# A change to a kernel

A Trainium2 kernel in Tile for eight cores. Each change is traced through the code before it is run; then its result is given, and at the end why.

## The inputs

From the reference program:

~~~python
kernel_name = 'mk_early_fusion_d1_tok_img256_r4_0d6dc0'
~~~

The reference program's inputs, by name, type and shape, before any split over the cores:

~~~text
x: bfloat16 [2, 64, 128, 64]
txt: bfloat16 [2, 128, 64]
L0_tok_W: bfloat16 [64, 1152]
L0_attn_W_qkv: bfloat16 [64, 192]
L0_attn_b_qkv: bfloat16 [192]
L0_attn_W_out: bfloat16 [64, 64]
L0_attn_b_out: bfloat16 [64]
L0_ffn_ln1_w: bfloat16 [64]
L0_ffn_ln2_w: bfloat16 [64]
L0_ffn_wq: bfloat16 [64, 64]
L0_ffn_wk: bfloat16 [32, 64]
L0_ffn_wv: bfloat16 [32, 64]
L0_ffn_wo: bfloat16 [64, 64]
L0_ffn_router_w: bfloat16 [8, 64]
L0_ffn_w1: bfloat16 [8, 170, 64]
L0_ffn_w2: bfloat16 [8, 64, 170]
L0_ffn_w3: bfloat16 [8, 170, 64]
~~~

## The kernel

This version passes the check below. Parts that the changes do not touch are left out, as marked.

~~~python
import numpy as np
import ml_dtypes
from concourse import mybir
import concourse.bass as bass
BF = mybir.dt.bfloat16
F32 = mybir.dt.float32
FR = mybir.dt.float32r
H16 = mybir.dt.float16
I32 = mybir.dt.int32
ET = mybir.EngineType
ALU = mybir.AluOpType
ACTF = mybir.ActivationFunctionType
AX = mybir.AxisListType
GROUPS = [list(range(8))]
NE, HID = 8, 170
ROUNDS = [[0, 2], [1, 3, 7], [4, 5, 6, 8]]
def input_shard_spec():
    return {}
def _width(kb):
    return 144 - 16 * kb
def _tables():
    bf = ml_dtypes.bfloat16
# ... lines 23 to 26 left out
    for a in range(7):
        for h in range(2):
            for p in range(8):
                t = 8 * h + p
                for f in range(9):
                    cb[a * 18 + f, h, p, a] = np.cos(2 * np.pi * f * t / 16) / 4
                    if 0 < f < 8:
                        cb[a * 18 + 9 + f, h, p, a] = -np.sin(2 * np.pi * f * t / 16) / 4
    k = np.cos(np.pi * np.arange(4) / 8)
    fac = 1 + np.arange(20000) / 20000
    v = (fac[:, None] * k / 4).astype(np.float32)
    fac = float(fac[np.argmin(np.abs(v.astype(np.float16).astype(np.float32) / v - 1).max(axis=1))])
    cb *= fac
    cs = cb[:, 1].sum(axis=1)
    t0 = np.concatenate([cb.reshape(128, 112), cs.reshape(128, 7)], axis=1).astype(np.float16)
    zs = np.zeros((128, 64), np.float32)
    for j in range(2):
        zs[32 * j + 16, 32 * j:32 * j + 32] = 1
    sv = np.zeros((128, 16), np.float32)
    for p in range(128):
        if p % 64 >= 48:
            sv[p, p % 64 - 48] = 1
    t1 = np.concatenate([ident, pm, pm, zs, sv], axis=1).astype(bf)
    gs = np.zeros((8, 4, 128), np.float32)
    for j in range(4):
        gs[2 * j + 1, j, 0:64] = 1
        gs[2 * j, j, 64:128] = 1
    t2 = gs.reshape(8, 512).astype(bf)
    k = np.arange(1152)
    kpos = (128 * (k // 128) + 16 * ((k % 16) // 2) + 2 * ((k % 128) // 16) + k % 2).astype(np.float32).reshape(1, 1152)
    pc = np.zeros((8, 128, 120), np.float32)
    inv = 1.0 / 10000.0 ** (np.arange(0, 16, 2, dtype=np.float32) / 16)
    for i in range(8):
        for t in range(3):
# ... lines 61 to 83 left out
PAIRS = [(0, 2), (4, 6), (1, 3), (5, 7)]
def kernel(tc, ins, outs):
    nc = tc.nc
    V, S, T, G, SY = nc.vector, nc.scalar, nc.tensor, nc.gpsimd, nc.sync
# ... lines 88 to 95 left out
    pid_s = SY.partition_id()
    pid_a = S.partition_id()
    pid_g = G.partition_id()
    MAN = {ET.PE, ET.Activation, ET.DVE}
    redo, redo2 = tc.alloc_semaphore("redo"), tc.alloc_semaphore("redo2")
    with tc.sbuf_pool(name="sb", bufs=1) as sb:
        def tile(name, shape, dt=BF):
            return sb.tile(shape, dt, name=name)
        EP5 = tile("EP5", [128, 1], F32)
        EP6 = tile("EP6", [128, 1], F32)
        EP11 = tile("EP11", [128, 1], F32)
        SHIFT = tile("SHIFT", [128, 1], F32)
        EP38 = tile("EP38", [128, 1], F32)
        Wn = tile("Wn", [126, 9, 64])
        Wl = tile("Wl", [18, 64])
        TB0 = tile("TB0", [128, 119], H16)
        TB1 = tile("TB1", [128, 336])
        GS = tile("GS", [8, 512])
        MK = tile("MK", [128, 9, 128], F32)
        PC = tile("PC", [128, 120], F32)
        X = tile("X", [128, 2, 16, 64])
        XL = tile("XL", [128, 2, 64])
        TX = tile("TX", [32, 64])
        Wqkv = tile("Wqkv", [64, 192])
        Wout = tile("Wout", [64, 64])
        BQ = tile("BQ", [128, 192])
        BV = tile("BV", [64, 1])
        BO = tile("BO", [64, 1])
        LN = tile("LN", [128, 2])
        WQ3 = tile("WQ3", [128, 64])
        WO = tile("WO", [64, 64])
        RW = tile("RW", [8, 64])
        WA = tile("WA", [128, 8, 2, 64])
        WB = tile("WB", [64, 8, 2, 64])
        W2 = tile("W2", [64, 8, 192])
        WS = tile("WS", [128, 2, 64])
        HT = tile("HT", [128, 3, 128], F32)
        QC = tile("QC", [64, 2, 32])
        YNC = tile("YNC", [64, 2, 2, 128], H16)
        RK = tile("RK", [128, 3, 2, 4, 16], H16)
        RQ = tile("RQ", [128, 3, 2, 2, 4, 16], H16)
        VA = tile("VA", [128, 2, 9, 96], FR)
        ONE = tile("ONE", [128, 1])
        WOP = tile("WOP", [64, 2, 2, 32])
        OUT = tile("OUT", [128, 128])
        OUTC = tile("OUTC", [16, 128])
        PL1 = tile("PL1", [64, 2, 66])
        IDR = tile("IDR", [128, 128], FR)
        IDH = tile("IDH", [128, 128], H16)
        IDF = tile("IDF", [128, 128], F32)
        IDD = tile("IDD", [128, 64], F32)
        ZS = tile("ZS", [64, 64], FR)
        KQ = tile("KQ", [128, 2], F32)
        RHS1 = tile("RHS1", [128, 320], F32)
        RHS2 = tile("RHS2", [64, 192], F32)
        CVO = tile("CVO", [64, 1], F32)
        BQF = tile("BQF", [128, 192], F32)
        WO2 = tile("WO2", [64, 2, 64])
        RWT = tile("RWT", [64, 8], F32)
        W13 = tile("W13", [128, 8, 192])
        W2A = tile("W2A", [128, 8, 64])
        W2B = tile("W2B", [128, 4, 64])
        with tc.manual_schedule(engines=MAN | {ET.SP}):
            G.memset(EP5[:], 1e-5)
            G.memset(EP6[:], 1e-6)
            G.memset(EP11[:], 1e-11)
            G.memset(SHIFT[:], -4.0)
            G.memset(EP38[:], 1.2e-38)
            W = ins["L0_tok_W"]
            x2 = x.rearrange("b c t v -> c b t v")
            SY.dma_start(out=Wn[:], in_=W[0:63, :].rearrange("(g a) (f c) -> (a f) g c", a=7, f=18))
            SY.dma_start(out=Wl[:], in_=W[63:64, :].rearrange("a (f c) -> (a f) c", f=18))
            S.dma_start(out=TB0[:], in_=t0_d[:, :])
            S.dma_start(out=PC[:], in_=pc_d[bass.ds(pid_a, 1), :, :].rearrange("a p f -> (a p) f"))
            SY.dma_start(out=X[0:64], in_=x2[:, :, bass.ds(pid_s * 16, 16), :])
            S.dma_start(out=X[64:128, :, 0:8, :], in_=x2[:, :, bass.ds(pid_a * 16 + 8, 8), :])
            halo = 16 * ((pid_g + 1) % 8)
            G.dma_start(out=X[64:128, :, 8:16, :], in_=x2[:, :, bass.ds(halo, 8), :])
            S.preload_act_table_set("natural_log_exp_and_others")
            SY.dma_start(out=TB1[:], in_=t1_d[:, :])
            G.dma_start(out=Wqkv[:], in_=ins["L0_attn_W_qkv"][:, :])
            tv = txt.rearrange("b (t i u) c -> b t i u c", i=8, u=2)
            SY.dma_start(out=TX[:], in_=tv[:, :, bass.ds(pid_s, 1), :, :].rearrange("b t i u c -> b t (i u) c"))
            SY.dma_start(out=XL[64:128], in_=x2[:, :, 127, :])
            G.dma_start(out=Wout[:], in_=ins["L0_attn_W_out"][:, :])
            G.dma_start(out=BQ[:], in_=ins["L0_attn_b_qkv"][:].unsqueeze(0).to_broadcast([128, 192]))
# ... lines 182 to 219 left out
            G.tensor_copy(PdF[:], Pd)
            G.memset(W2[:, :, 170:192], 0.0)
            G.dma_start(out=W2[:, :, 0:170], in_=ins["L0_ffn_w2"].rearrange("e c h -> c e h"))
            G.memset(RK[:], 0.0)
            G.memset(RQ[:], 0.0)
            G.memset(KQ[:], 0.0)
            G.memset(WOP[:], 0.0)
            G.tensor_copy(WOP[:, :, :, 0:16], WO[:].rearrange("p (g a d) -> p a g d", a=2, g=2))
            G.tensor_copy(ZS[:], TB1[0:64, 256:320])
            pp_cm = tc.psum_pool(name="p1", bufs=1)
            pp = pp_cm.__enter__()
            def pa(shape, dt=F32, tag="a", bufs=3):
                return pp.tile(shape, dt, tag=tag, bufs=bufs, name=tag)
            WP = pa([128, 8, 64])
            WSP = pa([128, 64])
            for h in range(2):
                for g in range(9):
# ... lines 237 to 241 left out
            WE = tile("WE", [128, 8, 2, 64])
            S.activation(WE[:, :, 0, :], WP[:], ACTF.Copy, scale=unscale)
            V.scalar_tensor_tensor(WE[:, 0:4, 1, :], in0=WP[:, 0:4], scalar=unscale, in1=WE[:, 0:4, 0, :], op0=ALU.mult, op1=ALU.subtract)
            V.scalar_tensor_tensor(WE[:, 4:8, 1, :], in0=WP[:, 4:8], scalar=unscale, in1=WE[:, 4:8, 0, :], op0=ALU.mult, op1=ALU.subtract)
# ... lines 246 to 248 left out
            HP = [pa([128, 128]), pa([128, 128])]
            def tokens(n, p0, p1):
                for p in range(p0, p1):
                    T.matmul(HP[n][:], lhsT=WE[:, p].rearrange("q a o -> q (a o)"), rhs=X[:, :, 8 * n + p, :], start=p == 0, stop=n == 0 and p == 7)
# ... lines 253 to 268 left out
            TXP = pa([64, 32], BF, tag="w", bufs=2)
# ... lines 270 to 285 left out
            PS1 = [pp.tile([128, 320], F32, tag="tri", bufs=3, name="PS1") for t in range(3)]
# ... lines 287 to 298 left out
            lnf = tile("lnf", [128, 2], F32)
# ... lines 300 to 303 left out
            WQT = tile("WQT", [64, 128], F32)
# ... lines 305 to 310 left out
            T.matmul(w_ps5[:], lhsT=PdF[:, 0:64], rhs=WQT[:], start=True, stop=True)
            S.copy(RHS2[:, 0:128], w_ps5[:])
            G.tensor_copy(RHS2[:, 128:192], RHS1[0:64, 256:320])
            for b in range(1):
                wo_ps = pa([64, 2, 64], BF, tag="w", bufs=2)
                for a in range(2):
                    T.transpose(wo_ps[:, a, :], WOP[:, a].rearrange("p g d -> p (g d)"), id64)
                S.copy(WO2[:], wo_ps[:])
            rw_ps = pa([64, 8], BF, tag="w", bufs=2)
            T.transpose(rw_ps[:], RW[:], ident[0:8, 0:8])
            S.activation(RWT[:], rw_ps[:], ACTF.Copy, scale=lnf[0:64, 1:2])
            def expert_weights(e2):
                wp = pa([128, 2, 192], BF, tag="w", bufs=2)
                for k in range(2):
                    e = 2 * e2 + k
                    T.transpose(wp[:, k, 0:128], WA[:, e].rearrange("p a c -> p (a c)"), ident)
                    T.transpose(wp[:, k, 128:192], WB[:, e].rearrange("p a c -> p (a c)"), id64)
                S.activation(W13[:, 2 * e2:2 * e2 + 2, :], wp[:], ACTF.Copy, scale=lnf[:, 1:2])
            expert_weights(0)
            QKV = tile("QKV", [128, 3, 192], H16)
            S2t = tile("S2t", [128, 3, 2, 64])
# ... lines 332 to 336 left out
            rk4 = tile("rk4", [128, 5], F32)
            V.tensor_scalar(rk4[:, 0:3], sums[:, :, 1], 1e-7, None, op0=ALU.add)
            V.reciprocal(rk4[:, 0:3], rk4[:, 0:3])
            V.tensor_tensor(rk4[:, 3:5], rk4[:, 2:3].to_broadcast([128, 2]), PC[:, 114:116], op=ALU.mult)
# ... lines 341 to 347 left out
            BB = tile("BB", [128, 3, 64], F32)
# ... lines 349 to 352 left out
            KV = [KVa, KVb]
# ... lines 354 to 359 left out
            for t in range(2):
                for b in range(2):
                    sl = slice(64 * b, 64 * b + 64)
                    T.matmul(KV[b][:, 64:65], lhsT=K2s[sl, t, :], rhs=ONE[sl], start=False, stop=False, skip_group_check=True)
            for b in range(2):
                T.matmul(KV[b][:, 64:65], lhsT=K2s[0:32, 2 + b, :], rhs=ONE[0:32], start=False, stop=True, skip_group_check=True)
            V.tensor_copy(PL1[:, 0, 0:65], KVa[:, 0:65])
            S.copy(PL1[:, 1, 0:65], KVb[:, 0:65])
            EV1 = tile("EV1", [64, 8, 132])
            with tc.collective(replica_groups=GROUPS, shared_outs=[EV1[:]], sems=1) as cc:
                (s1,) = cc.sems
                n = cc.remote_dma_broadcast_einops(EV1[:], PL1[:].rearrange("p a f -> p (a f)"), remote_sem=s1, repeat="R p f -> S p R f")
                cc.wait_inc(s1, n, acquire=[EV1[:]])
            expert_weights(1)
            H1P = [pa([64, 160]), pa([64, 128])]
            h1 = [H1P[0][:, 0:128], H1P[1][:], H1P[0][:, 128:160]]
            for t in range(3):
                m = 128 if t < 2 else 32
                T.matmul(h1[t], lhsT=IDD[:], rhs=HT[:, t, 0:m], start=t < 2, stop=False, skip_group_check=True)
                T.matmul(h1[t], lhsT=BB[:, t, :], rhs=IDF[:, 0:m], start=False, stop=False, skip_group_check=True)
            for t in range(3):
                V.scalar_tensor_tensor(S2t[:, t, 0, :], in0=QKV[:, t, 0:64], scalar=1.0, in1=QKV[:, t, 0:64], op0=ALU.mult, op1=ALU.mult, accum_out=sums[:, t, 0:1])
            q4s = tile("q4s", [128, 3], F32)
            den = tile("den", [128, 3], F32)
            for t in range(3):
                S.activation(sqj[:], S2t[:, t, 0, :], ACTF.Square, accum_out=q4s[:, t:t + 1])
            V.tensor_scalar(den[:], sums[:, :, 0], 1e-7, 1e-12, op0=ALU.add, op1=ALU.mult)
            S.activation(q4s[:], q4s[:], ACTF.Ln, bias=EP38[:])
            S.activation(q4s[:], q4s[:], ACTF.Exp, scale=0.5)
            V.tensor_tensor(den[:], q4s[:], den[:], op=ALU.max)
            V.reciprocal(den[:], den[:])
            Q2 = tile("Q2", [128, 3, 64])
            V.tensor_tensor(Q2[:], S2t[:, :, 0, :], den[:].unsqueeze(2).to_broadcast([128, 3, 64]), op=ALU.mult)
            QTP = pa([64, 3, 128], BF)
            for t in range(3):
                T.transpose(QTP[:, t, :], Q2[:, t, :], ident)
            Q2T = tile("Q2T", [64, 3, 128])
            S.copy(Q2T[:], QTP[:])
            for b in range(2):
                S.copy(QC[:, b, 16 * b:16 * b + 16], QTP[:, 2, 16 * b:16 * b + 16])
            M2P = pa([64, 2, 64], tag="w", bufs=2)
            for b in range(2):
                for r in range(8):
# ... lines 403 to 422 left out
            PS2 = [pp.tile([128, 192], F32, tag="tri", bufs=3, name="PS2") for t in range(3)]
            for t in range(3):
                T.matmul(PS2[t][:], lhsT=H1T[:, t, :], rhs=RHS2[:], start=True, stop=True)
            var2 = tile("var2", [128, 3], F32)
            r2 = tile("r2", [128, 3], F32)
            sc = tile("sc", [128, 3], F32)
            for t in range(3):
                S.activation(sqj[:], PS2[t][:, 128:192], ACTF.Square, accum_out=var2[:, t:t + 1])
            S.activation(sc[:], var2[:], ACTF.Ln, bias=EP11[:], scale=1.000001)
            S.activation(sc[:], sc[:], ACTF.Exp, scale=-0.5)
            rot = tile("rot", [128, 3, 6, 2, 2, 8], F32)
            ra = tile("ra", [128, 3, 6, 2, 8], F32)
            for t in range(3):
                V.tensor_tensor(rot[:, t].rearrange("p h s u d -> p h s (u d)"), PS2[t][:, 0:96].rearrange("p (h d) -> p h d", h=6).unsqueeze(2).to_broadcast([128, 6, 2, 16]),
                                PC[:, 32 * t:32 * t + 32].rearrange("p (s d) -> p s d", s=2).unsqueeze(1).to_broadcast([128, 6, 2, 16]), op=ALU.mult)
            for h0, h1_ in ((4, 6), (0, 4)):
# ... lines 439 to 452 left out
            KTP = [pa([128, 160], H16), pa([128, 128], H16)]
# ... lines 454 to 457 left out
            PL2 = tile("PL2", [128, 2, 144], H16)
            def by_query(dst, n):
                return dst[:, :, 0:128].rearrange("p b (v n) -> p n b v", n=2)[:, n]
            def by_batch(src):
                return src.rearrange("p (b v) -> p b v", b=2)
            V.tensor_copy(by_query(PL2, 0), by_batch(KTP[0][:, 0:128]))
# ... lines 464 to 474 left out
            V.tensor_copy(RQv[:, :, :, 0, :], qf[:])
            S.copy(RQv[:, :, :, 1, :], qf[:])
            V.tensor_tensor(RQv[:, :, :, 2, :], qf[:], RQv[:, :, :, 0, :], op=ALU.subtract)
            V.tensor_reduce(n2[:, 0:6], kq2[:, 0:6, :], axis=AX.X, op=ALU.add)
            G.tensor_tensor(kq2[:, 6:18, :], qf[:].rearrange("p t h d -> p (t h) d"), qf[:].rearrange("p t h d -> p (t h) d"), op=ALU.mult)
            V.tensor_reduce(KQ[:, 0:1], n2[:, 0:6], axis=AX.X, op=ALU.max)
            QT = tile("QT", [128, 2, 2, 144], H16)
            RQf = RQ[:].rearrange("p t a g u d -> p t a (g u d)")
            QP = [pa([128, 320], H16), pa([128, 256], H16)]
            for a in range(2):
# ... lines 485 to 487 left out
            for a in range(2):
                V.tensor_copy(by_query(QT[:, :, a, :], 0), by_batch(QP[0][:, 128 * a:128 * a + 128]))
                S.copy(by_query(QT[:, :, a, :], 1), by_batch(QP[1][:, 128 * a:128 * a + 128]))
                V.tensor_copy(QT[:, :, a, 128:144], by_batch(QP[0][:, 256 + 32 * a:288 + 32 * a]))
            S.activation(r2[:], var2[:], ACTF.Ln, bias=EP5[:])
            S.activation(r2[:], r2[:], ACTF.Exp, scale=-0.5)
            EVK = tile("EVK", [128, 8], F32)
            with tc.collective(replica_groups=GROUPS, shared_outs=[EVK[:]], sems=1) as cc:
                (s4,) = cc.sems
                n = cc.remote_dma_broadcast_einops(EVK[:].unsqueeze(2), KQ[:, 0:1], remote_sem=s4, repeat="R p f -> S p R f")
                cc.wait_inc(s4, n, acquire=[EVK[:]])
            hc2 = tile("hc2", [128, 3, 64], F32)
            for t in range(3):
                S.copy(hc2[:, t, :], PS2[t][:, 128:192])
            expert_weights(2)
            expert_weights(3)
            gx = tile("gx", [128, 3, 64], F32)
            w2p = pa([128, 8, 64], BF, tag="w", bufs=2)
            for e in range(8):
                T.transpose(w2p[:, e, :], W2[:, e, 0:128], id64)
            S.copy(W2A[:], w2p[:])
            w2q = pa([128, 4, 64], BF, tag="w", bufs=2)
            for j, (ea, eb) in enumerate(PAIRS):
                T.transpose(w2q[0:64, j, :], W2[:, ea, 128:192], id64)
                T.transpose(w2q[64:128, j, :], W2[:, eb, 128:192], id64)
            S.copy(W2B[:], w2q[:])
            pp_cm.__exit__(None, None, None)
            pp_cm = tc.psum_pool(name="p2", bufs=1)
            pp = pp_cm.__enter__()
            G.memset(VA[:, 0].bitcast(F32), 0.0)
            G.memset(VA[:, 1].bitcast(F32), 0.0)
            G.memset(VA[:, :, :, 16:17].bitcast(F32), 1.0)
            G.memset(VA[:, :, :, 80:81].bitcast(F32), 1.0)
            G.memset(YNC[:], 0.0)
            G.dma_start(out=MK[:].rearrange("p k f -> p (k f)"), in_=kp_d[:, :].to_broadcast([128, 1152]))
            KT = tile("KT", [128, 2, 9, 128], H16)
            def kt_copy(eng, b, k0, k1):
                (eng.copy if eng is S else eng.tensor_copy)(
                    KT[:, b, k0:k1, :].rearrange("p k (r u) -> p k r u", u=16),
                    EV2[:, :, 144 * b + 16 * k0:144 * b + 16 * k1].rearrange("p r (k u) -> p k r u", u=16))
            kt_copy(V, 0, 0, 3)
            kt_copy(S, 0, 3, 6)
            kt_copy(V, 0, 6, 9)
            kt_copy(G, 1, 0, 5)
            kt_copy(G, 1, 5, 9)
            YP = [pp.tile([64, 2, 144], F32, name="YP%d" % b) for b in range(2)]
            SP_, PT, OFF = {}, {}, {}
            def scores(b, rd):
                sp = pp.tile([128, 2, 512], F32, name="sp", tag="sp", bufs=2)
                off, offs = 0, []
                for kb in ROUNDS[rd]:
                    w = _width(kb)
                    for g in range(2):
                        T.matmul(sp[:, g, off:off + 2 * w], lhsT=KT[64 * g:64 * g + 64, b, kb, :],
                                 rhs=QT[64 * g:64 * g + 64, b, :, 16 * kb:144], start=True, stop=True)
                    offs.append(off)
                    off += 2 * w
                SP_[b, rd], OFF[b, rd] = sp, (offs, off)
            def probs(b, rd):
                offs, used = OFF[b, rd]
                pt = sb.tile([128, 2, 512], FR, name="pt", tag="pt", bufs=3)
                S.activation(pt[:, :, 0:used], SP_[b, rd][:, :, 0:used], ACTF.Exp, bias=SHIFT[:])
                for kb, o in zip(ROUNDS[rd], offs):
                    blk = pt[:, :, o:o + 2 * _width(kb)].rearrange("p g (a q) -> p g a q", a=2)[:, :, :, 0:16]
                    V.tensor_tensor(blk, blk, PC[:, 98:114].unsqueeze(1).unsqueeze(1).to_broadcast([128, 2, 2, 16]), op=ALU.mult)
                PT[b, rd] = pt
            def values(b):
                vp = [pp.tile([128, 9, 16], F32, name="vp%d" % g, tag="m", bufs=2) for g in range(2)]
                for kb in range(9):
                    for g in range(2):
                        sl = slice(64 * g, 64 * g + 64)
                        T.matmul(vp[g][:, kb, :], lhsT=KT[sl, b, kb, :], rhs=TB1[sl, 320:336], start=True, stop=True)
                for g in range(2):
                    V.tensor_copy(VA[:, b, :, 64 * g:64 * g + 16], vp[g][:])
            def outputs(b, rd):
                for kb, o in zip(ROUNDS[rd], OFF[b, rd][0]):
                    w = _width(kb)
                    for g in (1, 0):
                        T.matmul(YP[b][0:64 if g else 32, :, 16 * kb:144], lhsT=VA[:, b, kb, 32 * g:32 + 64 * g], rhs=PT[b, rd][:, g, o:o + 2 * w],
                                 start=(kb, g) == (0, 1), stop=(kb, g) == (8, 0), skip_group_check=True)
            YN = tile("YN", [64, 2, 2, 144], H16)
            YS = tile("YS", [64, 2, 2, 144], FR)
            ZR = tile("ZR", [64, 2, 2, 144], F32)
            def normalise(b):
                zp = [pp.tile([64, 144], F32, name="zp%d" % a, tag="m", bufs=2) for a in range(2)]
                for a in range(2):
                    V.tensor_copy(YS[:, b, a, :], YP[b][:, a, :])
                    T.matmul(zp[a][:], lhsT=ZS[:], rhs=YS[:, b, a, :], start=True, stop=True)
                    S.activation(ZR[:, b, a, :], zp[a][:], ACTF.Ln)
                for a in range(2):
                    S.activation(ZR[:, b, a, :], ZR[:, b, a, :], ACTF.Exp, scale=-1.0)
                    V.tensor_tensor(YN[:, b, a, :], YS[:, b, a, :], ZR[:, b, a, :], op=ALU.mult)
            KQ2 = tile("KQ2", [128, 2], F32)
            kqm = tile("kqm", [1, 2], F32)
            safe = tile("safe", [1, 1], I32)
# ... lines 583 to 585 left out
            values(0)
            for k in range(6):
                probs(*order[k])
                if k == 0:
                    for t in range(3):
                        V.tensor_scalar(gx[:, t, :], hc2[:, t, :], r2[:, t:t + 1], 8.0, op0=ALU.mult, op1=ALU.mult)
                if k + 2 < 6:
                    scores(*order[k + 2])
                if k == 1:
                    V.tensor_reduce(n2[:, 6:18], kq2[:, 6:18, :], axis=AX.X, op=ALU.add)
                    V.tensor_reduce(KQ2[:, 1:2], n2[:, 6:18], axis=AX.X, op=ALU.max)
                    V.tensor_reduce(KQ2[:, 0:1], EVK[:], axis=AX.X, op=ALU.max)
                if k == 2:
                    values(1)
                    kqt = pp.tile([1, 2, 128], F32, name="kqt", tag="m", bufs=2)
                    for u in range(2):
                        T.matmul(kqt[:, u, :], lhsT=KQ2[:, u:u + 1], rhs=IDF[:], start=True, stop=True)
                    V.tensor_reduce(kqm[:], kqt[:], axis=AX.X, op=ALU.max)
                    V.tensor_tensor(kqm[:, 0:1], kqm[:, 0:1], kqm[:, 1:2], op=ALU.mult)
                    V.tensor_scalar(safe[:], kqm[:, 0:1], SAFE2, None, op0=ALU.is_le)
                if k == 5:
                    normalise(0)
                outputs(*order[k])
                if k == 4:
                    is_safe = nc.values_load(safe[:], min_val=0, max_val=1)
            s8 = pp.tile([128, 2, 512], F32, name="s8", tag="sp", bufs=2)
            s8v = s8[:].rearrange("p a (k f) -> p (a k) f", f=128)
            s1_ = pp.tile([128, 288], F32, name="s1_", tag="m", bufs=2)
            MKC = tile("MKC", [16, 9, 128], F32)
            junk = tile("junk", [128, 8, 128], F32)
            RM = [tile("RM0", [128, 2, 4, 2], F32), tile("RMC", [16, 2, 4, 2], F32)]
            NM = [tile("NM0", [128, 2, 4], F32), tile("NMC", [16, 2, 4], F32)]
            NMT = tile("NMT", [4, 2, 144], F32)
            NB = tile("NB", [128, 2, 2, 2, 144], F32)
            ptr = tile("ptr", [128, 2, 512], FR)
            count = [0]
            def do(eng, method, *args, wait=True, **kw):
                if count[0] and wait:
                    eng.wait_ge(redo, count[0])
                getattr(eng, method)(*args, **kw).then_inc(redo, 1)
                count[0] += 1
            count2 = [0]
            def do2(eng, method, *args, wait=True, **kw):
                if count2[0] and wait:
                    eng.wait_ge(redo2, count2[0])
                getattr(eng, method)(*args, **kw).then_inc(redo2, 1)
                count2[0] += 1
            with tc.If(is_safe < 1):
                with tc.tile_critical(name="rowmax"):
# ... lines 635 to 637 left out
                    for b in range(2):
                        for g in range(2):
                            sl = slice(64 * g, 64 * g + 64)
                            for a in range(2):
                                for u, (q0, m, mk) in enumerate(((0, 128, MK), (128, 16, MKC))):
                                    for h in range(2):
                                        do(T, "matmul", s8[0:m, h, :], lhsT=QT[sl, b, a, q0:q0 + m], rhs=KT[sl, b, 4 * h:4 * h + 4, :], start=True, stop=True, wait=h == 0)
                                    do(T, "matmul", s1_[0:m, 0:128], lhsT=QT[sl, b, a, q0:q0 + m], rhs=KT[sl, b, 8, :], start=True, stop=True, wait=False)
                                    do(V, "tensor_tensor_reduce", junk[0:m], s8v[0:m], mk[0:m, 0:8, :], 1.0, -3.0e38, ALU.add, ALU.max, RM[u][:, a, 2 * b + g, 0:1])
                                    do(V, "tensor_tensor_reduce", junk[0:m, 0, :], s1_[0:m, 0:128], mk[0:m, 8, :], 1.0, -3.0e38, ALU.add, ALU.max, RM[u][:, a, 2 * b + g, 1:2])
# ... lines 648 to 657 left out
            with tc.If(is_safe < 1):
                with tc.tile_critical(name="redo"):
                    for b, rd in order:
                        offs, used = OFF[b, rd]
                        for k, (kb, o) in enumerate(zip(ROUNDS[rd], offs)):
                            w = _width(kb)
                            for g in range(2):
                                do2(T, "matmul", s8[:, g, o:o + 2 * w], lhsT=KT[64 * g:64 * g + 64, b, kb, :],
                                    rhs=QT[64 * g:64 * g + 64, b, :, 16 * kb:144], start=True, stop=True, wait=k == 0 and g == 0)
                        for kb, o in zip(ROUNDS[rd], offs):
                            sv = s8[:, :, o:o + 2 * _width(kb)].rearrange("p g (a q) -> p g a q", a=2)
# ... lines 669 to 674 left out
                        for k, (kb, o) in enumerate(zip(ROUNDS[rd], offs)):
                            w = _width(kb)
                            for g in (1, 0):
                                do2(T, "matmul", YP[b][0:64 if g else 32, :, 16 * kb:144], lhsT=VA[:, b, kb, 32 * g:32 + 64 * g], rhs=ptr[:, g, o:o + 2 * w],
                                    start=(kb, g) == (0, 1), stop=(kb, g) == (8, 0), skip_group_check=True, wait=k == 0 and g == 1)
                    s2v = s1_[0:64, :].rearrange("p (a q) -> p a q", a=2)
                    do2(V, "tensor_copy", YS[:, 0], YP[0][:])
                    do2(T, "matmul", s2v, lhsT=ZS[:], rhs=YS[:, 0], start=True, stop=True)
                    do2(S, "activation", ZR[:, 0], s2v, ACTF.Ln)
                    do2(S, "activation", ZR[:, 0], ZR[:, 0], ACTF.Exp, scale=-1.0)
                    do2(V, "tensor_tensor", YN[:, 0], YS[:, 0], ZR[:, 0], op=ALU.mult)
            normalise(1)
            for b in range(2):
                V.tensor_copy(YNC[:, b, :, 16 * b:16 * b + 16], YN[:, b, :, 128:144])
            op_ = pp.tile([128, 3, 64], F32, name="op_", tag="m", bufs=2)
            for n in range(2):
                for b in range(2):
                    for a in range(2):
                        T.matmul(op_[64 * b:64 * b + 64, n, :], lhsT=YN[:, b, a, n:128:2], rhs=WO2[:, a, :], start=a == 0, stop=a == 1, skip_group_check=True)
            for b in range(2):
                for a in range(2):
                    T.matmul(op_[:, 2, :], lhsT=YNC[:, b, a, :], rhs=WO2[:, a, :], start=(a, b) == (0, 0), stop=(a, b) == (1, 1), skip_group_check=True)
            xr = tile("xr", [128, 3, 64], F32)
            V.tensor_tensor(xr[:], op_[:], gx[:], op=ALU.add)
            pp_cm.__exit__(None, None, None)
            pp_cm = tc.psum_pool(name="p3", bufs=1)
# ... lines 701 to 711 left out
            acc = pp.tile([128, 4, 64], F32, name="acc")
# ... lines 713 to 716 left out
            ftp = [pp.tile([64, 160], F32, name="ftp0", tag="a", bufs=3), pp.tile([64, 128], F32, name="ftp1", tag="a", bufs=3)]
# ... lines 718 to 723 left out
            FTR = tile("FTR", [64, 3, 128], F32)
# ... lines 725 to 734 left out
            LP = pp.tile([128, 3, 8], F32, name="LP", tag="a", bufs=3)
# ... lines 736 to 740 left out
            E = tile("E", [128, 3, 8], F32)
            EM = tile("EM", [128, 3, 8], F32)
# ... lines 743 to 754 left out
            GF = tile("GF", [128, 4, 288])
            WGT = tile("WGT", [8, 288])
            def parts_of(c):
                kind, idx = chunks[c]
                return [(idx, 0, 128)] if kind == "A" else [(PAIRS[idx][0], 0, 64), (PAIRS[idx][1], 64, 64)]
            SIL, HPS = {}, {}
            def up(c):
                hp = pp.tile([128, 2, 512], F32, name="hp", tag="hp", bufs=2)
                for u in range(2):
                    lo = 0 if chunks[c + u][0] == "A" else 128
                    for e, q0, m in parts_of(c + u):
                        bb = 0 if e % 2 == 0 else 64
                        T.matmul(hp[q0:q0 + m, u, 0:288], lhsT=W13[bb:bb + 64, e, lo:lo + m], rhs=FT2[bb:bb + 64, :], start=True, stop=True)
                sil = sb.tile([128, 2, 288], BF, name="sil", tag="sil", bufs=3)
                S.activation(sil[:], hp[:, :, 0:288], ACTF.Silu)
                SIL[c], SIL[c + 1] = sil[:, 0, :], sil[:, 1, :]
            def gate(j):
                gp = pp.tile([128, 288], F32, name="gp", tag="a", bufs=3)
                T.matmul(gp[:], lhsT=GS[:, 128 * j:128 * j + 128], rhs=WGT[:], start=True, stop=True)
                V.tensor_tensor(GF[:, j, :], FT2[:], gp[:], op=ALU.mult)
            H3, HH = {}, {}
            def lin(c):
                h3s = [pp.tile([128, 288], F32, name="h3", tag="a", bufs=3) for u in range(2)]
# ... lines 778 to 786 left out
                for u in range(2):
                    hh = sb.tile([128, 288], BF, name="hh", tag="hh", bufs=4)
                    V.tensor_tensor(hh[:], SIL[c + u], h3s[u][:], op=ALU.mult)
                    HH[c + u] = hh
            def down(c):
                kind, idx = chunks[c]
                w2 = W2A[:, idx, :] if kind == "A" else W2B[:, idx, :]
                hh = HH[c]
                for t in range(2):
                    T.matmul(acc[:, t, :], lhsT=hh[:, 128 * t:128 * t + 128], rhs=w2, start=False, stop=c == 11, skip_group_check=True)
                for u in range(2):
                    T.matmul(acc[0:16, 2 + u, :], lhsT=hh[:, 256 + u:288:2], rhs=w2, start=False, stop=c == 11, skip_group_check=True)
            up(0)
            up(2)
            wgp = pp.tile([8, 288], BF, name="wgp", tag="a", bufs=3)
# ... lines 802 to 822 left out
            EVC = tile("EVC", [16, 8, 128])
# ... lines 824 to 834 left out
~~~

## The check

Each version is built for the chip and then run in the instruction-level simulator with its race detector on. The run must end, and the outputs must be finite and agree with the reference within bounds. A version can fail by a data race, a semaphore race, a deadlock, NaN or inf, wrong values, a read of memory that it has not written, or a refusal by the build. The simulator fills memory that was never written with NaN and refuses most reads of bytes that still belong to an earlier tile. Tile gives a tile its slot at its first write; tiles of one tag take their slots in the order in which the code first writes them, while other ready work may be reordered; a deadlock over slots is found when the kernel is built.

## Change 1, to the kernel above

~~~diff
--- before.py
+++ after.py
@@ -104,8 +104,10 @@
         EP5 = tile("EP5", [128, 1], F32)
         EP6 = tile("EP6", [128, 1], F32)
         EP11 = tile("EP11", [128, 1], F32)
+        LN8 = tile("LN8", [128, 1], F32)
         SHIFT = tile("SHIFT", [128, 1], F32)
         EP38 = tile("EP38", [128, 1], F32)
+        FZ = tile("FZ", [128, 512])
         Wn = tile("Wn", [126, 9, 64])
         Wl = tile("Wl", [18, 64])
         TB0 = tile("TB0", [128, 119], H16)
@@ -156,22 +158,24 @@
         W2A = tile("W2A", [128, 8, 64])
         W2B = tile("W2B", [128, 4, 64])
         with tc.manual_schedule(engines=MAN | {ET.SP}):
+            V.memset(FZ[:], 0.0)
             G.memset(EP5[:], 1e-5)
             G.memset(EP6[:], 1e-6)
             G.memset(EP11[:], 1e-11)
             G.memset(SHIFT[:], -4.0)
+            G.memset(LN8[:], float(np.log(8.0)))
             G.memset(EP38[:], 1.2e-38)
             W = ins["L0_tok_W"]
             x2 = x.rearrange("b c t v -> c b t v")
             SY.dma_start(out=Wn[:], in_=W[0:63, :].rearrange("(g a) (f c) -> (a f) g c", a=7, f=18))
             SY.dma_start(out=Wl[:], in_=W[63:64, :].rearrange("a (f c) -> (a f) c", f=18))
             S.dma_start(out=TB0[:], in_=t0_d[:, :])
+            S.preload_act_table_set("natural_log_exp_and_others")
             S.dma_start(out=PC[:], in_=pc_d[bass.ds(pid_a, 1), :, :].rearrange("a p f -> (a p) f"))
             SY.dma_start(out=X[0:64], in_=x2[:, :, bass.ds(pid_s * 16, 16), :])
-            S.dma_start(out=X[64:128, :, 0:8, :], in_=x2[:, :, bass.ds(pid_a * 16 + 8, 8), :])
+            SY.dma_start(out=X[64:128, :, 0:8, :], in_=x2[:, :, bass.ds(pid_s * 16 + 8, 8), :])
             halo = 16 * ((pid_g + 1) % 8)
             G.dma_start(out=X[64:128, :, 8:16, :], in_=x2[:, :, bass.ds(halo, 8), :])
-            S.preload_act_table_set("natural_log_exp_and_others")
             SY.dma_start(out=TB1[:], in_=t1_d[:, :])
             G.dma_start(out=Wqkv[:], in_=ins["L0_attn_W_qkv"][:, :])
             tv = txt.rearrange("b (t i u) c -> b t i u c", i=8, u=2)
@@ -228,8 +232,13 @@
             G.tensor_copy(ZS[:], TB1[0:64, 256:320])
             pp_cm = tc.psum_pool(name="p1", bufs=1)
             pp = pp_cm.__enter__()
-            def pa(shape, dt=F32, tag="a", bufs=3):
+            def pa(shape, dt=F32, tag="a", bufs=2):
                 return pp.tile(shape, dt, tag=tag, bufs=bufs, name=tag)
+            wtile = [pp.tile([128, 512], F32, tag="warm", bufs=1, name="warm")]
+            def warm(*cols):
+                for n in cols:
+                    T.matmul(wtile[0][:, 0:n], lhsT=FZ[:, 0:128], rhs=FZ[:, 0:n], start=True, stop=True, skip_group_check=True)
+            warm(512, 512, 512)
             WP = pa([128, 8, 64])
             WSP = pa([128, 64])
             for h in range(2):
@@ -319,13 +328,16 @@
             rw_ps = pa([64, 8], BF, tag="w", bufs=2)
             T.transpose(rw_ps[:], RW[:], ident[0:8, 0:8])
             S.activation(RWT[:], rw_ps[:], ACTF.Copy, scale=lnf[0:64, 1:2])
-            def expert_weights(e2):
+            def expert_weights(e2, eng=None):
                 wp = pa([128, 2, 192], BF, tag="w", bufs=2)
                 for k in range(2):
                     e = 2 * e2 + k
                     T.transpose(wp[:, k, 0:128], WA[:, e].rearrange("p a c -> p (a c)"), ident)
                     T.transpose(wp[:, k, 128:192], WB[:, e].rearrange("p a c -> p (a c)"), id64)
-                S.activation(W13[:, 2 * e2:2 * e2 + 2, :], wp[:], ACTF.Copy, scale=lnf[:, 1:2])
+                if eng is V:
+                    V.tensor_scalar(W13[:, 2 * e2:2 * e2 + 2, :], wp[:], lnf[:, 1:2], None, op0=ALU.mult)
+                else:
+                    S.activation(W13[:, 2 * e2:2 * e2 + 2, :], wp[:], ACTF.Copy, scale=lnf[:, 1:2])
             expert_weights(0)
             QKV = tile("QKV", [128, 3, 192], H16)
             S2t = tile("S2t", [128, 3, 2, 64])
@@ -370,7 +382,6 @@
                 (s1,) = cc.sems
                 n = cc.remote_dma_broadcast_einops(EV1[:], PL1[:].rearrange("p a f -> p (a f)"), remote_sem=s1, repeat="R p f -> S p R f")
                 cc.wait_inc(s1, n, acquire=[EV1[:]])
-            expert_weights(1)
             H1P = [pa([64, 160]), pa([64, 128])]
             h1 = [H1P[0][:, 0:128], H1P[1][:], H1P[0][:, 128:160]]
             for t in range(3):
@@ -379,6 +390,9 @@
                 T.matmul(h1[t], lhsT=BB[:, t, :], rhs=IDF[:, 0:m], start=False, stop=False, skip_group_check=True)
             for t in range(3):
                 V.scalar_tensor_tensor(S2t[:, t, 0, :], in0=QKV[:, t, 0:64], scalar=1.0, in1=QKV[:, t, 0:64], op0=ALU.mult, op1=ALU.mult, accum_out=sums[:, t, 0:1])
+            expert_weights(1, V)
+            expert_weights(2, V)
+            expert_weights(3, V)
             q4s = tile("q4s", [128, 3], F32)
             den = tile("den", [128, 3], F32)
             for t in range(3):
@@ -430,6 +444,9 @@
                 S.activation(sqj[:], PS2[t][:, 128:192], ACTF.Square, accum_out=var2[:, t:t + 1])
             S.activation(sc[:], var2[:], ACTF.Ln, bias=EP11[:], scale=1.000001)
             S.activation(sc[:], sc[:], ACTF.Exp, scale=-0.5)
+            S.activation(r2[:], var2[:], ACTF.Ln, bias=EP5[:])
+            S.activation(r2[:], r2[:], ACTF.Exp, scale=-0.5, bias=LN8[:])
+            gx = tile("gx", [128, 3, 64], F32)
             rot = tile("rot", [128, 3, 6, 2, 2, 8], F32)
             ra = tile("ra", [128, 3, 6, 2, 8], F32)
             for t in range(3):
@@ -478,6 +495,15 @@
             V.tensor_reduce(n2[:, 0:6], kq2[:, 0:6, :], axis=AX.X, op=ALU.add)
             G.tensor_tensor(kq2[:, 6:18, :], qf[:].rearrange("p t h d -> p (t h) d"), qf[:].rearrange("p t h d -> p (t h) d"), op=ALU.mult)
             V.tensor_reduce(KQ[:, 0:1], n2[:, 0:6], axis=AX.X, op=ALU.max)
+            w2p = pa([128, 8, 64], BF, tag="w", bufs=2)
+            for e in range(8):
+                T.transpose(w2p[:, e, :], W2[:, e, 0:128], id64)
+            S.copy(W2A[:], w2p[:])
+            w2q = pa([128, 4, 64], BF, tag="w", bufs=2)
+            for j, (ea, eb) in enumerate(PAIRS):
+                T.transpose(w2q[0:64, j, :], W2[:, ea, 128:192], id64)
+                T.transpose(w2q[64:128, j, :], W2[:, eb, 128:192], id64)
+            S.copy(W2B[:], w2q[:])
             QT = tile("QT", [128, 2, 2, 144], H16)
             RQf = RQ[:].rearrange("p t a g u d -> p t a (g u d)")
             QP = [pa([128, 320], H16), pa([128, 256], H16)]
@@ -489,28 +515,13 @@
                 V.tensor_copy(by_query(QT[:, :, a, :], 0), by_batch(QP[0][:, 128 * a:128 * a + 128]))
                 S.copy(by_query(QT[:, :, a, :], 1), by_batch(QP[1][:, 128 * a:128 * a + 128]))
                 V.tensor_copy(QT[:, :, a, 128:144], by_batch(QP[0][:, 256 + 32 * a:288 + 32 * a]))
-            S.activation(r2[:], var2[:], ACTF.Ln, bias=EP5[:])
-            S.activation(r2[:], r2[:], ACTF.Exp, scale=-0.5)
             EVK = tile("EVK", [128, 8], F32)
             with tc.collective(replica_groups=GROUPS, shared_outs=[EVK[:]], sems=1) as cc:
                 (s4,) = cc.sems
                 n = cc.remote_dma_broadcast_einops(EVK[:].unsqueeze(2), KQ[:, 0:1], remote_sem=s4, repeat="R p f -> S p R f")
                 cc.wait_inc(s4, n, acquire=[EVK[:]])
-            hc2 = tile("hc2", [128, 3, 64], F32)
-            for t in range(3):
-                S.copy(hc2[:, t, :], PS2[t][:, 128:192])
-            expert_weights(2)
-            expert_weights(3)
-            gx = tile("gx", [128, 3, 64], F32)
-            w2p = pa([128, 8, 64], BF, tag="w", bufs=2)
-            for e in range(8):
-                T.transpose(w2p[:, e, :], W2[:, e, 0:128], id64)
-            S.copy(W2A[:], w2p[:])
-            w2q = pa([128, 4, 64], BF, tag="w", bufs=2)
-            for j, (ea, eb) in enumerate(PAIRS):
-                T.transpose(w2q[0:64, j, :], W2[:, ea, 128:192], id64)
-                T.transpose(w2q[64:128, j, :], W2[:, eb, 128:192], id64)
-            S.copy(W2B[:], w2q[:])
+            for t in range(3):
+                S.activation(gx[:, t, :], PS2[t][:, 128:192], ACTF.Copy, scale=r2[:, t:t + 1])
             pp_cm.__exit__(None, None, None)
             pp_cm = tc.psum_pool(name="p2", bufs=1)
             pp = pp_cm.__enter__()
@@ -530,6 +541,7 @@
             kt_copy(V, 0, 6, 9)
             kt_copy(G, 1, 0, 5)
             kt_copy(G, 1, 5, 9)
+            wtile[0] = pp.tile([128, 512], F32, tag="warm", bufs=1, name="warm")
             YP = [pp.tile([64, 2, 144], F32, name="YP%d" % b) for b in range(2)]
             SP_, PT, OFF = {}, {}, {}
             def scores(b, rd):
@@ -552,13 +564,12 @@
                     V.tensor_tensor(blk, blk, PC[:, 98:114].unsqueeze(1).unsqueeze(1).to_broadcast([128, 2, 2, 16]), op=ALU.mult)
                 PT[b, rd] = pt
             def values(b):
-                vp = [pp.tile([128, 9, 16], F32, name="vp%d" % g, tag="m", bufs=2) for g in range(2)]
+                vp = pp.tile([128, 2, 9, 16], F32, name="vp", tag="m", bufs=1)
                 for kb in range(9):
                     for g in range(2):
                         sl = slice(64 * g, 64 * g + 64)
-                        T.matmul(vp[g][:, kb, :], lhsT=KT[sl, b, kb, :], rhs=TB1[sl, 320:336], start=True, stop=True)
-                for g in range(2):
-                    V.tensor_copy(VA[:, b, :, 64 * g:64 * g + 16], vp[g][:])
+                        T.matmul(vp[:, g, kb, :], lhsT=KT[sl, b, kb, :], rhs=TB1[sl, 320:336], start=True, stop=True)
+                V.tensor_copy(VA[:, b].rearrange("p k (g c) -> p g k c", c=16)[:, 0::4], vp[:])
             def outputs(b, rd):
                 for kb, o in zip(ROUNDS[rd], OFF[b, rd][0]):
                     w = _width(kb)
@@ -569,11 +580,12 @@
             YS = tile("YS", [64, 2, 2, 144], FR)
             ZR = tile("ZR", [64, 2, 2, 144], F32)
             def normalise(b):
-                zp = [pp.tile([64, 144], F32, name="zp%d" % a, tag="m", bufs=2) for a in range(2)]
+                zpt = pp.tile([64, 2, 144], F32, name="zp", tag="m", bufs=1)
+                zp = [zpt[:, a, :] for a in range(2)]
                 for a in range(2):
                     V.tensor_copy(YS[:, b, a, :], YP[b][:, a, :])
-                    T.matmul(zp[a][:], lhsT=ZS[:], rhs=YS[:, b, a, :], start=True, stop=True)
-                    S.activation(ZR[:, b, a, :], zp[a][:], ACTF.Ln)
+                    T.matmul(zp[a], lhsT=ZS[:], rhs=YS[:, b, a, :], start=True, stop=True)
+                    S.activation(ZR[:, b, a, :], zp[a], ACTF.Ln)
                 for a in range(2):
                     S.activation(ZR[:, b, a, :], ZR[:, b, a, :], ACTF.Exp, scale=-1.0)
                     V.tensor_tensor(YN[:, b, a, :], YS[:, b, a, :], ZR[:, b, a, :], op=ALU.mult)
@@ -586,31 +598,30 @@
             values(0)
             for k in range(6):
                 probs(*order[k])
-                if k == 0:
-                    for t in range(3):
-                        V.tensor_scalar(gx[:, t, :], hc2[:, t, :], r2[:, t:t + 1], 8.0, op0=ALU.mult, op1=ALU.mult)
                 if k + 2 < 6:
                     scores(*order[k + 2])
                 if k == 1:
                     V.tensor_reduce(n2[:, 6:18], kq2[:, 6:18, :], axis=AX.X, op=ALU.add)
                     V.tensor_reduce(KQ2[:, 1:2], n2[:, 6:18], axis=AX.X, op=ALU.max)
                     V.tensor_reduce(KQ2[:, 0:1], EVK[:], axis=AX.X, op=ALU.max)
-                if k == 2:
+                if k == 1:
                     values(1)
-                    kqt = pp.tile([1, 2, 128], F32, name="kqt", tag="m", bufs=2)
-                    for u in range(2):
-                        T.matmul(kqt[:, u, :], lhsT=KQ2[:, u:u + 1], rhs=IDF[:], start=True, stop=True)
+                if k == 3:
                     V.tensor_reduce(kqm[:], kqt[:], axis=AX.X, op=ALU.max)
                     V.tensor_tensor(kqm[:, 0:1], kqm[:, 0:1], kqm[:, 1:2], op=ALU.mult)
                     V.tensor_scalar(safe[:], kqm[:, 0:1], SAFE2, None, op0=ALU.is_le)
                 if k == 5:
                     normalise(0)
                 outputs(*order[k])
+                if k == 2:
+                    kqt = pp.tile([1, 2, 128], F32, name="kqt", tag="m", bufs=1)
+                    for u in range(2):
+                        T.matmul(kqt[:, u, :], lhsT=KQ2[:, u:u + 1], rhs=IDF[:], start=True, stop=True)
                 if k == 4:
                     is_safe = nc.values_load(safe[:], min_val=0, max_val=1)
             s8 = pp.tile([128, 2, 512], F32, name="s8", tag="sp", bufs=2)
             s8v = s8[:].rearrange("p a (k f) -> p (a k) f", f=128)
-            s1_ = pp.tile([128, 288], F32, name="s1_", tag="m", bufs=2)
+            s1_ = pp.tile([128, 288], F32, name="s1_", tag="m", bufs=1)
             MKC = tile("MKC", [16, 9, 128], F32)
             junk = tile("junk", [128, 8, 128], F32)
             RM = [tile("RM0", [128, 2, 4, 2], F32), tile("RMC", [16, 2, 4, 2], F32)]
@@ -686,7 +697,7 @@
             normalise(1)
             for b in range(2):
                 V.tensor_copy(YNC[:, b, :, 16 * b:16 * b + 16], YN[:, b, :, 128:144])
-            op_ = pp.tile([128, 3, 64], F32, name="op_", tag="m", bufs=2)
+            op_ = pp.tile([128, 3, 64], F32, name="op_", tag="m", bufs=1)
             for n in range(2):
                 for b in range(2):
                     for a in range(2):
~~~

### Trace

1. The hunks in order.
 - New tiles `LN8` [128,1] F32 and `FZ` [128,512] BF.
 - Memsets of both (V for FZ, G for LN8). The table preload moves up the S queue, and the load of `X[64:128, :, 0:8, :]` moves from S/`pid_a` to SY/`pid_s`.
 - `pa` default becomes `bufs=2` for tag "a". New tag "warm" (1 slot) and three matmuls on it.
 - `expert_weights` gains a V path; calls 1, 2 and 3 move behind the `sums` loop (tag "w").
 - `r2` is computed after `sc`, with `bias=LN8[:]`. The `w2p`/`w2q` transposes move ahead of `QP`. `hc2` goes, and `gx` is written on S from `PS2`.
 - Pool p2: a "warm" tile, and tag "m" drops from 2 slots to 1 for `vp`, `zp`, `kqt`, `s1_`, `op_`.
 - `values(1)` moves to k=1, `kqt` to the end of k=2, its reduction to k=3.

2. Bank count of p1. Before, over the printed tags: "a" 3, "w" 2, "tri" 3, total 8. The largest "a" tile is `WP`, 8*64*4 = 2048 B, one bank. After: 2+2+3+1 = 8. The "warm" tile is 512*4 = 2048 B, one bank. The PSUM page of the Trainium skill gives 8 banks of 2 KiB per partition, so the sum fits exactly. The room for "warm" was paid for by one slot of "a".

3. Warm matmuls. `V.memset(FZ[:], 0.0)` writes all 512 columns first, and `FZ[:, 0:128]` and `FZ[:, 0:n]` with n=512 read only those. Moving width 512 and output 2048 B in one bank are within the limits. All three use `start=True` on the same engine and nothing reads the result. This closes.

4. Does every use of tag "a" manage with two slots? The code is walked in order of first write.
 - `WP` is written, then `WSP`. `WP` is read by `S.activation(WE[:, :, 0, :], WP[:]...)` and the two V operations, so its slot comes back. `HP[0]`, `HP[1]` are two more; how they are consumed is partly left out.
 - `KVa`/`KVb` are allocated in left-out lines; their tag is not visible. They are read by the two `PL1` copies before the first collective, so they end there.
 - `H1P = [pa([64, 160]), pa([64, 128])]`: both default to tag "a" with `bufs=2`. First writes: t=0 writes `H1P[0][:, 0:128]`, t=1 writes `H1P[1]`, t=2 writes `H1P[0][:, 128:160]`. Both slots are now taken.
 - The next "a" tile is `QTP = pa([64, 3, 128], BF)`, also with the default tag. The diff leaves this line alone. It needs a third live slot unless one of the `H1P` tiles has ended.

5. Has an `H1P` tile ended before `QTP`? Both matmuls of the `h1` loop carry `stop=False`, so each of the three regions is still an open sum. Between that loop and `QTP` the printed lines are contiguous: the `sums` loop, the three `expert_weights` calls (tag "w"), `q4s`, `den`, `Q2`. None reads `h1`. The sums are therefore unread when the first `T.transpose(QTP[:, t, :], Q2[:, t, :], ident)` comes.

6. Where is the last use of `H1P`? Lines 403 to 422 are left out, inside the `M2P` block and before `PS2`. The next printed use is `T.matmul(PS2[t][:], lhsT=H1T[:, t, :], ...)`, with `H1T` produced in that gap. The open sums on `h1` have no other place to be completed and read. `Q2T`, made by `S.copy(Q2T[:], QTP[:])`, and `QC`, also copied from `QTP`, have no printed consumer between their copies and the gap either, so they feed the same block.

7. The cycle. `QTP`'s first write waits for a slot of "a". A slot is released only after every accessor of an `H1P` tile. Those accessors follow `QTP` in the code, on T as well, and T is under `manual_schedule` (`MAN` contains `ET.PE`), so they sit behind the transpose. Could the slots be taken in another order? Tiles of one tag are first written in code order, so `QTP` cannot go ahead of `H1P`. With three slots it got the third; with two, nothing frees one. This is a deadlock over slots that the build finds.

8. Tag "w" with the moved calls. `expert_weights(1, V)` to `(3, V)` take two slots in turn, each freed by a V `tensor_scalar` that needs only `wp` and `lnf`. V's earlier queue entries are the `sums` operations on `QKV`, which do not depend on those transposes. `M2P` and later `w2p`, `w2q` follow. `lnf[:, 1:2]` is a [128,1] F32 scalar, legal with a BF16 PSUM input and an SBUF output. No cycle here.

9. `r2` and `gx`. `G.memset(LN8[:], float(np.log(8.0)))` precedes its read. exp(-0.5 ln(v+1e-5) + ln 8) equals 8 times the old `r2`, so `gx` = 8*r2*h as before. The old readers of `r2` and `hc2` in the k=0 block go with them. `PS2` uses all three "tri" slots and is read by S before p1 closes.

10. Pool p2. `YP0`, `YP1` one bank each, "sp" two slots of 4096 B = 4 banks, "m" 1, "warm" 1: total 8. `vp` is 2*9*16*4 = 1152 B, one bank; each matmul starts on its own columns and none accumulates, so the cleared bits lose nothing. `VA[:, b]` viewed as 6 groups of 16, `[:, 0::4]`, gives groups 0 and 4: columns 0:16 and 64:80, the same as before.

11. Tag "m" with one slot. `values(0)`, `values(1)` at k=1, `kqt` after k=2's `outputs`, read by V at k=3, then `zp` at k=5. Each is consumed by V or S without needing the next tile. `safe` is written at k=3 and loaded at k=4. `KQ2` is written at k=1, before `kqt`. These close. The p2 "warm" tile has no printed write; it needs no slot without one.

12. Loads. `X[64:128, :, 0:8, :]` takes `pid_s*16+8`, the same rows as before, on the engine that owns `pid_s`. SBUF growth is 1024 B for `FZ` and a small `LN8`, less `hc2` at 768 B, which is small.

13. Weighing. The one fault found is tag "a": `H1P[0]` and `H1P[1]` hold both slots with unread open sums while `QTP` needs a third, and `H1P` can only finish behind `QTP`. It holds on every schedule and comes at build time, ahead of any run-time matter. The only doubt is the hidden tail of `h1`, which the open sums and `H1T` place after `QTP`. The forecast is a deadlock found when the kernel is built.

Verdict before the run: it deadlocks (chance of passing: 5 in 100).

### Result

The version deadlocked.

~~~text
concourse.bass_interp.DeadlockException: Deadlock detected!
Tile a_449 (needed by I-450, InstMatmult from kernel.py::409) is waiting for a slot of tag 'a' (without tag= or offset=, a tile's tag is its name) of pool 'p1' (bufs=2); all of that tag's slots are held by a_408, a_409.
If the tiles on a line above must be live at the same time, raise bufs= for their tag or give some of them another tag.
Core 0, ins I-451, InstMatmult from kernel.py::409 deadlocked waiting for instruction I-450, InstMatmult from kernel.py::409 to start in instruction I-451
Core 0, ins I-452, InstMatmult from kernel.py::409 deadlocked waiting for instruction I-450, InstMatmult from kernel.py::409 to start in instruction I-452
Core 0, ins I-454, InstTensorCopy from kernel.py::411 deadlocked waiting for instruction I-451, InstMatmult from kernel.py::409 to complete in instruction I-454
Core 0, ins I-454, InstTensorCopy from kernel.py::411 deadlocked waiting for instruction I-450, InstMatmult from kernel.py::409 to complete in instruction I-454
Core 0, ins I-455, InstTensorCopy from kernel.py::413 deadlocked waiting for instruction I-451, InstMatmult from kernel.py::409 to complete in instruction I-455
Core 0, ins I-455, InstTensorCopy from kernel.py::413 deadlocked waiting for instruction I-450, InstMatmult from kernel.py::409 to complete in instruction I-455
Core 0, ins I-455, InstTensorCopy from kernel.py::413 deadlocked waiting for instruction I-454, InstTensorCopy from /op
~~~

## Trying a fix

Step 7 found this cycle. In the message, a_449 is `QTP`, its first transpose is I-450, and a_408 and a_409 are the two `H1P` tiles holding both slots of "a". `QTP` needs a slot outside "a"; "w" recycles there without needing a ninth bank.

~~~diff
--- before.py
+++ after.py
@@ -405,5 +405,5 @@
             Q2 = tile("Q2", [128, 3, 64])
             V.tensor_tensor(Q2[:], S2t[:, :, 0, :], den[:].unsqueeze(2).to_broadcast([128, 3, 64]), op=ALU.mult)
-            QTP = pa([64, 3, 128], BF)
+            QTP = pa([64, 3, 128], BF, tag="w", bufs=2)
             for t in range(3):
                 T.transpose(QTP[:, t, :], Q2[:, t, :], ident)
~~~

The expert tiles leave "w" through V's `tensor_scalar`; `QTP` takes one slot and `M2P` the other, and `w2p` and `w2q` come later. `QTP` needs 768 B and p1 stays at 8 banks. `KTP` and `QP` can share two "a" slots in turn. A further "a" tile in lines 403 to 422 could still lack one. In p2, `vp` now takes both row tiles in one bank, an exposure this patch leaves. A pass is likely. Chance of passing: 80 in 100.

The patched version failed with a data race.

~~~text
concourse.bass_interp.WorkerRaceCondition: Worker process crashed during simulation: 1 (exit code 1), 2 (exit code 1), 3 (exit code 1), 4 (exit code 1), 6 (exit code 1), 7 (exit code 1), 8 (exit code 1)
Worker 1 raised bass_rust.PsumBankConflict: PSUM bank conflict (core 0): PE WRITE(vp_632) and the earlier PE WRITE(vp_632) both use PSUM bank 7, partitions 0-31, and nothing orders them: the earlier instruction is PE instruction #310 and engine PE is only synchronized with PE instructions through #288. PSUM collision: two Tensor Engine matmuls from different row tiles (stationary operands at SBUF partitions 0 and 64, tiling mode 64x128) write the same PSUM bank quadrant (partitions 0-127 and 0-127) without ordering. The PE array runs different row tiles of one tiling mode concurrently; on trn2 [cut]
[cut]
~~~

### A second try, on top of the first

The first fault is gone: the run gets past `QTP`, and a second fault that it hid shows. The two writes named are both PE matmuls on `vp_632`, bank 7, row tiles at SBUF partitions 0 and 64. PE instruction #310 is the later or the earlier one, as the message words it the earlier; PE is synchronized only through #288. The message is cut after "on trn2". Change 1 merged two `vp` tiles, one per `g`, into one 1152 B tile, so one bank, while `sl` still alternates between partitions 0:64 and 64:128. Queue order does not order different row tiles of one tiling mode. A repair must separate them by bank or by a wait. p2 counts 2+4+1+1 = 8 banks, so one tile per `g` in the single "m" slot is used: the second waits for V's copy of the first. `zp` and `op_` read row tile 0 only, and `kqt` spans 128 rows.

~~~diff
--- before.py
+++ after.py
@@ -565,10 +565,10 @@
                 PT[b, rd] = pt
             def values(b):
-                vp = pp.tile([128, 2, 9, 16], F32, name="vp", tag="m", bufs=1)
-                for kb in range(9):
-                    for g in range(2):
-                        sl = slice(64 * g, 64 * g + 64)
-                        T.matmul(vp[:, g, kb, :], lhsT=KT[sl, b, kb, :], rhs=TB1[sl, 320:336], start=True, stop=True)
-                V.tensor_copy(VA[:, b].rearrange("p k (g c) -> p g k c", c=16)[:, 0::4], vp[:])
+                for g in range(2):
+                    vp = pp.tile([128, 9, 16], F32, name="vp", tag="m", bufs=1)
+                    sl = slice(64 * g, 64 * g + 64)
+                    for kb in range(9):
+                        T.matmul(vp[:, kb, :], lhsT=KT[sl, b, kb, :], rhs=TB1[sl, 320:336], start=True, stop=True)
+                    V.tensor_copy(VA[:, b, :, 64 * g:64 * g + 16], vp[:])
             def outputs(b, rd):
                 for kb, o in zip(ROUNDS[rd], OFF[b, rd][0]):
~~~

Each `vp` tile now holds one row tile's nine matmuls, and the next tile's first write waits for V's copy, which waits for those matmuls. The same columns of `VA` are written, and p2 stays at 8 banks. The added PE wait at k=1 sits behind V's read of `EVK`, whose sends come earlier, so no cycle forms. A remaining risk is a further conflict in left-out lines or a later fault that the race hid; a pass is likely. Chance of passing: 84 in 100.

The patched version passed the check.

The passing run confirms that nothing else in the patched version, which was not run on a chip, fails the check; `QTP` on tag "w" and the split `vp` cure both faults. Given up are the merged `vp` with its single copy into `VA`, and the overlap of the two row tiles. "A repair must separate them by bank or by a wait" is too narrow: one 128-row stationary operand leaves no second row tile.

## Why change 1 failed

A tile returns its slot only after its last accessor. Tiles that must be live together need more `bufs` or another tag, as the message advises. Before the change the third slot of "a" protected `QTP`: it could be written while both `H1P` sums were still open.

The second fault has its own rule. The PSUM page of the Trainium skill says that different row tiles may not access one bank at the same time, and that software must order them; Tile gives two TensorE writes queue order only. Before the change each `g` had its own `vp` tile, and two live tiles never share a bank, so no order was needed.

On a chip. The build stops while the instructions are being ordered, so no program exists and nothing reaches a chip.

The trace in hindsight. The forecast was right. Steps 4, 5 and 7 decided it. Step 6 rested on left-out lines for the end of `h1`, and step 4 on left-out lines for `KVa`/`KVb`; the result settles the first, since two tiles still held the slots at I-450.

Step 10 is incomplete: it clears the merged `vp` by the cleared bits alone and does not ask which row tiles write the bank. Step 13 therefore counts one fault where there were two. The deadlock came first and hid the collision; the run of the first try showed it, and the patched version removes it by giving the one "m" slot to one `g` at a time.

The recounts hold: 2+2+3+1 = 8 banks in p1, 2+4+1+1 = 8 in p2, 1152 B for the merged `vp`.

To carry over. When a change lowers the `bufs` of a tag, walk every tile of that tag in code order, those that take it by default and those on lines the diff leaves alone included. At each first write, count the earlier tiles whose last access cannot come before that write. When it merges PSUM tiles to save a bank, also check which row tiles of the PE array write the merged one.
